# A change to a kernel

A Trainium2 kernel in Tile. Each change is traced through the code before it is run; then its result is given, and at the end why.

## The kernel

This version passes the check below.

~~~python
from contextlib import ExitStack
import concourse.bass as bass
import concourse.tile as tile
from concourse import mybir
from concourse._compat import with_exitstack
F32 = mybir.dt.float32
I32 = mybir.dt.int32
AF = mybir.ActivationFunctionType
ALU = mybir.AluOpType
AX = mybir.AxisListType
P = 128
B, S, D = 8, 112, 512
NT = B * S
TT = NT // P
SP = P - S
ND = D // P
HALF = NT // 2
H, DH = 16, 128
GH = 4
NG = H // GH
M, MC = 375, 125
NM = M // MC
XH, XD = 32, 16
GW = 32
VW = 32
E, TOPK, FF = 8, 2, 352
FCH = ((0, 128), (128, 128), (256, 96))
SH = 704
SL = 64
NE = NT // SL
NU = (NT * TOPK - E) // SL + E
NS = (NU + 1) // 2
NU = 2 * NS
LN_EPS, RMS_EPS = 1e-5, 1e-6
C_ID = 0
C_MASK = C_ID + P
C_TRI = C_MASK + S
C_EO = C_TRI + E * E
C_UP = C_EO + 2
C_STEP = C_UP + P
C_INC = C_STEP + NE
C_TILE = C_INC + E * E
C_SUM = C_TILE + NU
C_END = C_SUM + E
def seq(ap, b):
    if b:
        return ap[..., (b - 1) * P : (b - 1) * P + S]
    axes = " ".join("abcd"[: len(ap.shape) - 1])
    return ap.rearrange(f"{axes} (t i) -> {axes} t i", t=TT)[..., S:]
def like_seq(ap, b):
    if b:
        return ap
    axes = " ".join("abcd"[: len(ap.shape) - 1])
    return ap.rearrange(f"{axes} (t i) -> {axes} t i", t=TT)
@with_exitstack
def decoder_layer(
    ctx: ExitStack, tc: tile.TileContext, x, ctxT, wqk, wv_all, wo, wx, wgate, wsgu, wsd, wegu, wed_a, wed_b, consts, out
):
    nc = tc.nc
    PSUM = bass.MemoryType.PSUM
    cpool = ctx.enter_context(tc.tile_pool(name="const", bufs=1))
    dpool = ctx.enter_context(tc.tile_pool(name="dram", bufs=1, space=bass.MemoryType.DRAM))
    xpool = ctx.enter_context(tc.tile_pool(name="resid", bufs=1))
    lnpool = ctx.enter_context(tc.tile_pool(name="ln", bufs=2))
    wpool = ctx.enter_context(tc.tile_pool(name="weights", bufs=3))
    mm = ctx.enter_context(tc.tile_pool(name="mm", bufs=4, space=PSUM))
    sc = ctx.enter_context(tc.tile_pool(name="sc", bufs=4, space=PSUM))
    attention = ctx.enter_context(ExitStack())
    xnpool = attention.enter_context(tc.tile_pool(name="normed", bufs=1))
    ctxpool = attention.enter_context(tc.tile_pool(name="ctx", bufs=2))
    cst = cpool.tile([P, C_END], F32, name="cst")
    ident = cst[:, C_ID : C_ID + P]
    mask = cst[:S, C_MASK : C_MASK + S]
    tri = cst[:, C_TRI : C_TRI + E * E]
    eps_ln = cpool.tile([P, 1], F32, name="eps_ln")
    nc.vector.memset(eps_ln, LN_EPS)
    eps_rms = cpool.tile([P, 1], F32, name="eps_rms")
    nc.vector.memset(eps_rms, RMS_EPS)
    xs = []
    for t in range(TT):
        r = xpool.tile([P, D], F32, name=f"x{t}")
        (nc.scalar if t % 2 else nc.sync).dma_start(out=r, in_=x[t * P : (t + 1) * P, :])
        xs.append(r)
    nc.gpsimd.dma_start(out=cst, in_=consts)
    gw = cpool.tile([P, ND, GW], F32, name="gw")
    ones = cpool.tile([P, P], F32, name="ones")
    nc.vector.memset(ones, 1.0)
    zeros = cpool.tile([P, D], F32, name="zeros")
    nc.gpsimd.memset(zeros, 0.0)
    slots = dpool.tile([NS * P, D], F32, name="slots")
    routed = dpool.tile([NS * P, D], F32, name="routed")
    def psum(pool, name):
        return pool.tile([P, 512], F32, tag=pool.name, name=name)
    def load_w(pool, src, name):
        t = pool.tile([P, 4, 512], F32, tag="w", name=name)
        nc.sync.dma_start(out=t, in_=src)
        return t
    def load_ctx(b):
        t = ctxpool.tile([P, ND, M], F32, name=f"ctx{b}", tag="ctx")
        with tc.issue_after(first_weights):
            nc.sync.dma_start(out=t, in_=ctxT[b])
        return t
    def ln_begin(name):
        return lnpool.tile([P, TT, 2], F32, tag="mv", name=f"mv_{name}")
    def ln_stats(mv, t):
        st = lnpool.tile([P, 6], F32, tag="st", name="st")
        nc.vector.bn_stats(st, xs[t])
        nc.vector.bn_aggr(mv[:, t, :], st)
    def ln_rstd(mv, lo, hi):
        rs = lnpool.tile([P, TT], F32, tag="rs", name="rs")
        nc.scalar.activation(rs[:, lo:hi], mv[:, lo:hi, 1], AF.Sqrt, bias=eps_ln)
        nc.vector.reciprocal(rs[:, lo:hi], rs[:, lo:hi])
        return rs
    def ln_normed(mv, rs, t):
        xn = lnpool.tile([P, D], F32, tag="xn", name="xn")
        nc.vector.tensor_scalar(xn, xs[t], mv[:, t, 0:1], rs[:, t : t + 1], ALU.subtract, ALU.mult)
        return xn
    def ln_apply(mv, rs, t, xnT):
        xn = ln_normed(mv, rs, t)
        pt = psum(mm, "ln_t")
        for c in range(ND):
            nc.tensor.transpose(pt[:, c * P : (c + 1) * P], xn[:, c * P : (c + 1) * P], ident)
        nc.scalar.copy(xnT[:, :, t * P : (t + 1) * P], pt.rearrange("p (c s) -> p c s", c=ND))
    xn1 = xnpool.tile([P, ND, NT], F32, tag="xnT", name="xn1")
    mv1 = ln_begin("1")
    def norm1(lo, hi):
        for t in range(lo, hi):
            ln_stats(mv1, t)
        return [ln_rstd(mv1, lo, hi)] * (hi - lo)
    rs1 = norm1(0, 2) + norm1(2, 4)
    for t in range(4):
        ln_apply(mv1, rs1[t], t, xn1)
    mv2 = ln_begin("2")
    with ExitStack() as sa:
        wvpool = sa.enter_context(tc.tile_pool(name="weights_vo", bufs=2))
        xcp = sa.enter_context(tc.tile_pool(name="x_sums", bufs=1))
        wcp = sa.enter_context(tc.tile_pool(name="w_sums", bufs=3))
        up = sa.enter_context(tc.tile_pool(name="part", bufs=2))
        qkp = sa.enter_context(tc.tile_pool(name="qk", bufs=1))
        vp = sa.enter_context(tc.tile_pool(name="v", bufs=TT))
        v0p = sa.enter_context(tc.tile_pool(name="v0", bufs=2))
        sp = sa.enter_context(tc.tile_pool(name="soft", bufs=3))
        zp = sa.enter_context(tc.tile_pool(name="z", bufs=1))
        def softmax(b, qT, kT, q0):
            ps = psum(sc, "s")
            for h in range(GH):
                nc.tensor.matmul(
                    like_seq(ps[:S, h * S : (h + 1) * S], b),
                    qT[:, h, (b - 1) * P : (b - 1) * P + S] if b else q0[:, h, :],
                    seq(kT[:, h, :], b),
                    start=True,
                    stop=True,
                )
            s = sp.tile([S, GH, S], F32, tag="s", name="s", bufs=5)
            nc.vector.tensor_tensor(
                s,
                ps[:S, : GH * S].rearrange("q (h p) -> q h p", h=GH),
                mask[:, None, :].to_broadcast([S, GH, S]),
                ALU.add,
            )
            mx = sp.tile([S, GH], F32, tag="mx", name="mx")
            nc.vector.tensor_reduce(mx, s, AX.X, ALU.max)
            nc.vector.tensor_tensor(s, s, mx[:, :, None].to_broadcast([S, GH, S]), ALU.subtract)
            nc.scalar.activation(s, s, AF.Exp, scale=float(DH) ** -0.5)
            sm = sp.tile([S, GH], F32, tag="sm", name="sm")
            nc.vector.tensor_reduce(sm, s, AX.X, ALU.add)
            nc.vector.reciprocal(sm, sm)
            nc.gpsimd.tensor_tensor(s, s, sm[:, :, None].to_broadcast([S, GH, S]), ALU.mult)
            return s
        def turn(s):
            pt = psum(sc, "pT")
            for h in range(GH):
                nc.tensor.transpose(pt[:S, h * S : (h + 1) * S], s[:, h, :], ident[:S, :S])
            sT = sp.tile([S, GH, S], F32, tag="sT", name="sT")
            nc.scalar.copy(sT, pt[:S, : GH * S].rearrange("p (h q) -> p h q", h=GH))
            return sT
        def weighted(b, sT, v, zT):
            pz = psum(sc, "z")
            for h in range(GH):
                nc.tensor.matmul(
                    pz[:, h * S : (h + 1) * S],
                    v[:S, h * DH : (h + 1) * DH],
                    sT[:, h, :],
                    start=True,
                    stop=True,
                )
            nc.vector.tensor_copy(
                seq(zT, b), like_seq(pz[:, : GH * S].rearrange("p (h q) -> p h q", h=GH), b)
            )
        xc = xcp.tile([P, 4, 2, HALF], F32, name="xc")
        def token_sums():
            a11, a12 = xn1[:, 0:2, :HALF], xn1[:, 2:4, :HALF]
            a21, a22 = xn1[:, 0:2, HALF:], xn1[:, 2:4, HALF:]
            nc.vector.tensor_tensor(xc[:, 0], a21, a22, ALU.add)
            nc.vector.tensor_tensor(xc[:, 1], xc[:, 0], a11, ALU.subtract)
            nc.vector.tensor_tensor(xc[:, 2], a11, a21, ALU.subtract)
            nc.vector.tensor_tensor(xc[:, 3], a12, xc[:, 1], ALU.subtract)
        def pair_of_heads(w, h, dst, pool):
            b11, b12 = w[:, h, : D // 2], w[:, h + 1, : D // 2]
            b21, b22 = w[:, h, D // 2 :], w[:, h + 1, D // 2 :]
            t = wcp.tile([P, 4, D // 2], F32, tag="wc", name="wc")
            nc.gpsimd.tensor_tensor(t[:, 0], b12, b11, ALU.subtract)
            nc.gpsimd.tensor_tensor(t[:, 1], b22, t[:, 0], ALU.subtract)
            nc.gpsimd.tensor_tensor(t[:, 2], b22, b12, ALU.subtract)
            nc.gpsimd.tensor_tensor(t[:, 3], b21, t[:, 1], ALU.subtract)
            def product(wt, x):
                ps = psum(pool, "qk")
                for c in range(2):
                    nc.tensor.matmul(
                        ps[:, :HALF], wt[:, c * P : (c + 1) * P], x[:, c, :], start=(c == 0), stop=(c == 1)
                    )
                return ps[:, :HALF]
            def part(name):
                return up.tile([P, HALF], F32, tag=name, name=name)
            lo, hi = dst[:, h : h + 2, :HALF], dst[:, h : h + 2, HALF:]
            p1 = part("p1")
            nc.scalar.copy(p1, product(b11, xn1[:, 0:2, :HALF]))
            u2 = part("u2")
            nc.vector.tensor_tensor(u2, product(t[:, 1], xc[:, 1]), p1, ALU.add)
            p5 = part("p5")
            nc.scalar.copy(p5, product(t[:, 0], xc[:, 0]))
            u3 = part("u3")
            nc.vector.tensor_tensor(u3, product(t[:, 2], xc[:, 2]), u2, ALU.add)
            nc.gpsimd.tensor_tensor(hi[:, 1, :], p5, u3, ALU.add)
            nc.gpsimd.tensor_tensor(p5, p5, u2, ALU.add)
            nc.vector.tensor_tensor(lo[:, 0, :], product(b21, xn1[:, 2:4, :HALF]), p1, ALU.add)
            nc.vector.tensor_tensor(hi[:, 0, :], product(t[:, 3], xn1[:, 2:4, HALF:]), u3, ALU.add)
            nc.vector.tensor_tensor(lo[:, 1, :], product(b22, xc[:, 3]), p5, ALU.add)
        for g in range(NG):
            if g == 0:
                wq, wk = (wpool.tile([P, 4, 512], F32, tag="w", name=f"w{i}_0") for i in range(2))
                for h in range(GH):
                    for i, w in enumerate((wq, wk)):
                        nc.sync.dma_start(out=w[:, h, :], in_=wqk[i, g][:, h, :])
            else:
                wq, wk = (load_w(wpool, wqk[i, g], f"w{i}_{g}") for i in range(2))
            wv = load_w(wvpool, wv_all[g], f"w2_{g}")
            wog = wvpool.tile([P, 4, 512], F32, tag="w", name=f"wo_{g}")
            load = nc.sync.dma_start(out=wog, in_=wo[g])
            if g == 0:
                first_weights = load.ins
                with tc.issue_after(first_weights):
                    nc.sync.dma_start(out=gw, in_=wgate)
                    nc.sync.dma_start(
                        out=slots.rearrange("(j p) d -> p j d", p=P),
                        in_=zeros[:, None, :].to_broadcast([P, NS, D]),
                    )
            qT = qkp.tile([P, GH, NT], F32, tag="qT", name="qT")
            kT = qkp.tile([P, GH, NT], F32, tag="kT", name="kT")
            zT = zp.tile([P, GH, NT], F32, tag="zT", name="zT")
            for h in range(0, GH, 2):
                for w, dst, pool in ((wq, qT, mm), (wk, kT, sc)):
                    if g == 0 and h == 0 and dst is qT:
                        for half in range(2):
                            cols = bass.ds(half * HALF, HALF)
                            for i in range(2):
                                ps = psum(mm, "qk")
                                for c in range(ND):
                                    nc.tensor.matmul(
                                        ps[:, :HALF],
                                        w[:, i, c * P : (c + 1) * P],
                                        xn1[:, c, cols],
                                        start=(c == 0),
                                        stop=(c == ND - 1),
                                    )
                                nc.scalar.copy(dst[:, i, cols], ps[:, :HALF])
                            if half == 0:
                                rs1 = norm1(4, TT)
                                for t in range(4, TT):
                                    ln_apply(mv1, rs1[t - 4], t, xn1)
                                token_sums()
                        continue
                    pair_of_heads(w, h, dst, pool)
            soft, turned, vals = {}, {}, {}
            vals[0] = v0p.tile([S, GH * DH], F32, tag="v0", name="v0")
            def value(t):
                ps = psum(mm, "v")
                for c in range(ND):
                    nc.tensor.matmul(
                        ps, xn1[:, c, t * P : (t + 1) * P], wv[:, c, :], start=(c == 0), stop=(c == ND - 1)
                    )
                vals[t + 1] = vp.tile([P, GH * DH], F32, tag="v", name="v")
                nc.scalar.copy(vals[t + 1], ps)
                nc.sync.dma_start(out=vals[0][t * SP : (t + 1) * SP, :], in_=vals[t + 1][S:, :])
            def project_o(t):
                ps = psum(mm, "o")
                for h in range(GH):
                    nc.tensor.matmul(
                        ps,
                        zT[:, h, t * P : (t + 1) * P],
                        wog[:, h, :],
                        start=(h == 0),
                        stop=(h == GH - 1),
                    )
                nc.vector.tensor_tensor(xs[t], ps, xs[t], ALU.add)
                if g == NG - 1:
                    ln_stats(mv2, t)
            q0 = vp.tile([P, GH, S], F32, tag="q0", name="q0", bufs=1)
            nc.gpsimd.tensor_copy(like_seq(q0, 0), seq(qT, 0))
            for i, b in enumerate((1, 0, 2, 3, 4)):
                soft[b] = softmax(b, qT, kT, q0)
                value(i)
            for i in (5, 6):
                value(i)
            for b in (1, 0):
                turned[b] = turn(soft.pop(b))
            for b in range(1, B):
                if b + 4 < B:
                    soft[b + 4] = softmax(b + 4, qT, kT, q0)
                if b + 1 < B:
                    turned[b + 1] = turn(soft.pop(b + 1))
                weighted(b, turned.pop(b), vals.pop(b), zT)
                if b == 2:
                    weighted(0, turned.pop(0), vals.pop(0), zT)
                elif b > 2:
                    project_o(b - 3)
            project_o(TT - 2)
            project_o(TT - 1)
    mv3 = ln_begin("3")
    xn2 = xnpool.tile([P, ND, NT], F32, tag="xnT", name="xn2")
    xn3pool = ctx.enter_context(tc.tile_pool(name="normed3", bufs=1, side="right"))
    xn3 = xn3pool.tile([P, ND, NT], F32, name="xn3")
    with ExitStack() as xa:
        kvp = xa.enter_context(tc.tile_pool(name="kv", bufs=2))
        v1p = xa.enter_context(tc.tile_pool(name="v1", bufs=1))
        krp = xa.enter_context(tc.tile_pool(name="kraw", bufs=1))
        qp = xa.enter_context(tc.tile_pool(name="xq", bufs=2))
        qtp = xa.enter_context(tc.tile_pool(name="xqT", bufs=2))
        ep = xa.enter_context(tc.tile_pool(name="exp", bufs=5))
        otp = xa.enter_context(tc.tile_pool(name="oT", bufs=2))
        o0p = xa.enter_context(tc.tile_pool(name="oT0", bufs=1))
        op = xa.enter_context(tc.tile_pool(name="xo", bufs=2))
        wxk, wxv, wxq = (load_w(wpool, wx[i], f"wx{i}") for i in range(3))
        ctxs = {0: load_ctx(0)}
        rawk, rawq, keys, queries, turned = {}, {}, {}, {}, {}
        values = [v1p.tile([MC, NM, XH, VW], F32, name=f"v1_{i}") for i in range(2)]
        for v in values:
            nc.gpsimd.memset(v[:, :, :, XD:], 0.0)
            nc.gpsimd.memset(v[:, :, :, XD : XD + 1], 1.0)
        def head_squares(ps, n, dst, sums):
            nc.scalar.copy(dst, ps[:n, :])
            sq = krp.tile([P, 512], F32, tag="sq", name="sq", bufs=2)
            nc.gpsimd.tensor_tensor(sq[:n], dst, dst, ALU.mult)
            nc.vector.tensor_reduce(sums, sq[:n].rearrange("p (h d) -> p h d", h=XH), AX.X, ALU.add)
        def rms_scale(t):
            nc.scalar.activation(t, t, AF.Sqrt, bias=eps_rms[: t.shape[0]], scale=1.0 / XD)
            nc.vector.reciprocal(t, t)
        def project_k(b, m):
            if m == 0:
                rawk[b] = (
                    krp.tile([MC, NM, 512], F32, tag="kraw", name="kraw"),
                    krp.tile([MC, NM, XH], F32, tag="kss", name="kss"),
                )
            k, ss = rawk[b]
            ps = psum(mm, "k")
            for c in range(ND):
                nc.tensor.matmul(
                    ps[:MC, :],
                    ctxs[b][:, c, m * MC : (m + 1) * MC],
                    wxk[:, c, :],
                    start=(c == 0),
                    stop=(c == ND - 1),
                )
            head_squares(ps, MC, k[:, m, :], ss[:, m, :])
        def project_v(b, m):
            ps = psum(mm, "xv")
            for c in range(ND):
                nc.tensor.matmul(
                    ps[:MC, :],
                    ctxs[b][:, c, m * MC : (m + 1) * MC],
                    wxv[:, c, :],
                    start=(c == 0),
                    stop=(c == ND - 1),
                )
            nc.vector.tensor_copy(
                values[b % 2][:, m, :, :XD], ps[:MC, :].rearrange("p (h d) -> p h d", h=XH)
            )
        def project_q(t):
            q = qp.tile([P, 512], F32, tag="q", name="q")
            ss = qp.tile([P, XH], F32, tag="qss", name="qss")
            ps = psum(mm, "q")
            for c in range(ND):
                nc.tensor.matmul(
                    ps,
                    xn2[:, c, t * P : (t + 1) * P],
                    wxq[:, c, :],
                    start=(c == 0),
                    stop=(c == ND - 1),
                )
            head_squares(ps, P, q, ss)
            rawq[t] = (q, ss)
        def normed_q(t):
            q, qss = rawq.pop(t)
            rms_scale(qss)
            q3 = q.rearrange("p (h d) -> p h d", h=XH)
            nc.vector.tensor_tensor(q3, q3, qss[:, :, None].to_broadcast([P, XH, XD]), ALU.mult)
            pt = psum(mm, "qT")
            for c in range(ND):
                nc.tensor.transpose(pt[:, c * P : (c + 1) * P], q[:, c * P : (c + 1) * P], ident)
            nc.scalar.copy(xn2[:, :, t * P : (t + 1) * P], pt.rearrange("p (c s) -> p c s", c=ND))
        def spread_q(b):
            queries[b] = qtp.tile([P, ND, 2, S], F32, tag="qT2", name="qT2")
            for e in range(2):
                nc.vector.tensor_scalar(
                    like_seq(queries[b][:, :, e, :], b),
                    seq(xn2, b),
                    cst[:, C_EO + e : C_EO + e + 1],
                    None,
                    ALU.mult,
                )
        def normed_k(b):
            k, kss = rawk.pop(b)
            rms_scale(kss.rearrange("p m h -> p (m h)"))
            keys[b] = kvp.tile([P, ND, M], F32, tag="kT2", name="kT2")
            for m in range(NM):
                k3 = k[:, m, :].rearrange("p (h d) -> p h d", h=XH)
                nc.vector.tensor_tensor(
                    k3, k3, kss[:, m, :, None].to_broadcast([MC, XH, XD]), ALU.mult
                )
                pt = psum(mm, "kT")
                for c in range(ND):
                    nc.tensor.transpose(
                        pt[:, c * MC : (c + 1) * MC], k[:, m, c * P : (c + 1) * P], ident[:MC, :MC]
                    )
                nc.scalar.copy(
                    keys[b][:, :, m * MC : (m + 1) * MC],
                    pt[:, : ND * MC].rearrange("p (c s) -> p c s", c=ND),
                )
        def exp_scores(b, cp, m):
            e = ep.tile([MC, 2, 4, 2, S], F32, tag="e", name="e")
            strips = [psum(sc, f"xs{j}") for j in range(4)]
            for ci in range(2):
                for j in range(4):
                    rows = slice(32 * j, 32 * j + 32)
                    nc.tensor.matmul(
                        strips[j][:MC, ci * 2 * S : (ci + 1) * 2 * S],
                        keys[b][rows, 2 * cp + ci, m * MC : (m + 1) * MC],
                        queries[b][rows, 2 * cp + ci, :, :],
                        start=True,
                        stop=True,
                    )
            for j in range(4):
                nc.scalar.activation(
                    e[:, :, j, :, :].rearrange("p c e s -> p c (e s)"),
                    strips[j][:MC, : 4 * S].rearrange("p (c f) -> p c f", c=2),
                    AF.Exp,
                    scale=float(XD) ** -0.5,
                )
            return e
        def weigh(b, cp, es):
            ps = psum(mm, "pv")
            v = values[b % 2]
            for g in range(4):
                for m in range(NM):
                    for j in range(4):
                        h = 4 * g + j
                        nc.tensor.matmul(
                            ps[VW * j : VW * (j + 1), g * S : (g + 1) * S],
                            v[:, m, 16 * cp + h, :],
                            es[m][:, h // 8, (h % 8) // 2, h % 2, :],
                            start=(m == 0),
                            stop=(m == NM - 1),
                        )
            if cp == 0:
                if b == 0:
                    turned[0] = o0p.tile([P, 2, 4, S], F32, name="oT0")
                else:
                    turned[b] = otp.tile([P, 2, 4, P], F32, tag="oT", name="oT")
                    nc.gpsimd.tensor_copy(
                        turned[b][:, :, :, S:], turned[0][:, :, :, (b - 1) * SP : b * SP]
                    )
            nc.vector.tensor_copy(
                turned[b][:, cp, :, :S], ps[:, : 4 * S].rearrange("p (g s) -> p g s", g=4)
            )
        def attend(t):
            oT = turned.pop(t + 1)
            for cp in range(2):
                ps = psum(mm, "o_t")
                for g in range(4):
                    nc.tensor.transpose(ps[:, g * P : (g + 1) * P], oT[:, cp, g, :], ident)
                o = ps.rearrange("p (h d) -> p h d", h=16)
                r = op.tile([P, 16, 1], F32, tag="r", name="r")
                nc.vector.reciprocal(r, o[:, :, XD : XD + 1])
                w = op.tile([P, 16, XD], F32, tag="t", name="t")
                nc.vector.tensor_tensor(w, o[:, :, :XD], r.to_broadcast([P, 16, XD]), ALU.mult)
                half = xs[t][:, cp * 256 : (cp + 1) * 256]
                nc.gpsimd.tensor_tensor(half, half, w.rearrange("p h d -> p (h d)"), ALU.add)
            ln_stats(mv3, t)
        for m in range(NM):
            project_k(0, m)
        for lo, hi in ((0, 4), (4, TT)):
            rs2 = ln_rstd(mv2, lo, hi)
            for t in range(lo, hi):
                ln_apply(mv2, rs2, t, xn2)
                if t >= 1:
                    project_q(t - 1)
                if t >= 2:
                    normed_q(t - 2)
        project_q(TT - 1)
        normed_q(TT - 2)
        project_v(0, 0)
        normed_k(0)
        project_v(0, 1)
        normed_q(TT - 1)
        spread_q(0)
        project_v(0, 2)
        pending = None
        for b in range(B):
            for cp in range(2):
                es = []
                for m in range(NM):
                    es.append(exp_scores(b, cp, m))
                    if m == 0 and pending is not None:
                        weigh(*pending)
                    if m == 1 and cp == 0 and b >= 2:
                        attend(b - 2)
                    if b + 1 < B:
                        if cp == 0:
                            if m == 0:
                                ctxs[b + 1] = load_ctx(b + 1)
                            project_k(b + 1, m)
                        else:
                            project_v(b + 1, m)
                pending = (b, cp, es)
            if b + 1 < B:
                spread_q(b + 1)
                if b == 5:
                    rs3 = ln_rstd(mv3, 0, 4)
                normed_k(b + 1)
                if b == 5:
                    for t in range(4):
                        ln_apply(mv3, rs3, t, xn3)
        weigh(*pending)
        attend(TT - 1)
    attention.close()
    with ExitStack() as ff:
        ep = ff.enter_context(tc.tile_pool(name="experts", bufs=1))
        shp = ff.enter_context(tc.tile_pool(name="shared", bufs=1))
        gp = ff.enter_context(tc.tile_pool(name="silu", bufs=2))
        rp = ff.enter_context(tc.tile_pool(name="route", bufs=1))
        tp = ff.enter_context(tc.tile_pool(name="slot", bufs=2))
        hidden = shp.tile([P, 6, NT], F32, name="hidden")
        wex = ep.tile([P, E, ND, 2 * FF], F32, name="wex")
        def load_shared(i):
            w = load_w(wpool, wsgu[i], f"sw{i}")
            return w.rearrange("p c (i k f) -> p c i k f", i=2, k=2)
        def shared_chunk(i, half, w):
            cols = bass.ds(half * HALF, HALF)
            both = []
            for k, pool in ((0, mm), (1, sc))[: 2 if i < 5 else 1]:
                ps = psum(pool, "gu")
                for c in range(ND):
                    nc.tensor.matmul(
                        ps[:, :HALF], w[:, c, i % 2, k, :], xn3[:, c, cols], start=(c == 0), stop=(c == ND - 1)
                    )
                both.append(ps[:, :HALF])
            g = gp.tile([P, HALF], F32, tag="g", name="g")
            if i < 5:
                nc.scalar.activation(g, both[0], AF.Silu)
                nc.vector.tensor_tensor(hidden[:, i, cols], g, both[1], ALU.mult)
                return
            n = P // 2
            gate, up = both[0][:n], both[0][n:]
            low = min(4 * P - half * HALF, HALF)
            nc.scalar.activation(g[:n, :low], gate[:, :low], AF.Silu)
            nc.vector.tensor_tensor(
                hidden[:n, i, half * HALF : half * HALF + low], g[:n, :low], up[:, :low], ALU.mult
            )
            if low < HALF:
                nc.scalar.activation(g[n:, low:], gate[:, low:], AF.Silu)
                nc.vector.tensor_tensor(hidden[n:, i, 4 * P :], g[n:, low:], up[:, low:], ALU.mult)
        part = rp.tile([P, NT], F32, name="part")
        def route():
            for half, copy in ((0, nc.scalar.copy), (1, nc.vector.tensor_copy)):
                cols = bass.ds(half * HALF, HALF)
                pl = psum(mm, "lgT")
                for c in range(ND):
                    nc.tensor.matmul(
                        pl[GW * c : GW * (c + 1), :HALF], gw[:, c, :], xn3[:, c, cols], start=True, stop=True
                    )
                copy(part[:, cols], pl[:, :HALF])
            ps = psum(mm, "lg")
            for t in range(TT):
                nc.tensor.matmul(
                    ps[:, t * E : (t + 1) * E],
                    part[:, t * P : (t + 1) * P],
                    cst[:, C_SUM : C_SUM + E],
                    start=True,
                    stop=True,
                )
            red = rp.tile([P, TT], F32, name="red")
            p = rp.tile([P, TT, E], F32, name="prob")
            lg = ps[:, : TT * E].rearrange("p (b e) -> p b e", b=TT)
            full = [P, TT, E, E]
            def per_token(t):
                return t[:, :, None].to_broadcast([P, TT, E])
            nc.vector.tensor_reduce(red, lg, AX.X, ALU.max)
            nc.vector.tensor_tensor(p, lg, per_token(red), ALU.subtract)
            nc.scalar.activation(p, p, AF.Exp)
            tot = rp.tile([P, TT], F32, name="tot")
            nc.vector.tensor_reduce(tot, p, AX.X, ALU.add)
            nc.vector.reciprocal(tot, tot)
            nc.vector.tensor_tensor(p, p, per_token(tot), ALU.mult)
            other = p[:, :, None, :].to_broadcast(full)
            own = p[:, :, :, None].to_broadcast(full)
            above = rp.tile(full, F32, name="above")
            equal = rp.tile(full, F32, name="equal")
            nc.vector.tensor_tensor(above, other, own, ALU.is_gt)
            nc.vector.tensor_tensor(equal, other, own, ALU.is_equal)
            flat = equal.rearrange("p b i j -> p b (i j)")
            nc.vector.tensor_tensor(flat, flat, tri[:, None, :].to_broadcast([P, TT, E * E]), ALU.mult)
            nc.vector.tensor_tensor(above, above, equal, ALU.add)
            rank = rp.tile([P, TT, E], F32, name="rank")
            nc.vector.tensor_reduce(rank, above, AX.X, ALU.add)
            chosen = rp.tile([P, TT, E], F32, name="chosen")
            nc.vector.tensor_scalar(chosen, rank, float(TOPK), None, ALU.is_lt)
            before = psum(mm, "before")
            count = psum(mm, "count")
            c2 = chosen.rearrange("p b e -> p (b e)")
            nc.tensor.matmul(before[:, : TT * E], cst[:, C_UP : C_UP + P], c2, start=True, stop=True)
            nc.tensor.matmul(count[:, : TT * E], ones, c2, start=True, stop=True)
            run = rp.tile([P, TT + 1, E], F32, name="run")
            nc.vector.memset(run[:, 0, :], 0.0)
            for t in range(TT):
                nc.vector.tensor_tensor(run[:, t + 1, :], run[:, t, :], count[:, t * E : (t + 1) * E], ALU.add)
            steps = rp.tile([P, E, NE], F32, name="steps")
            nc.vector.tensor_tensor(
                steps,
                run[:, TT, :, None].to_broadcast([P, E, NE]),
                cst[:, None, C_STEP : C_STEP + NE].to_broadcast([P, E, NE]),
                ALU.is_gt,
            )
            units = rp.tile([P, E], F32, name="units")
            nc.vector.tensor_reduce(units, steps, AX.X, ALU.add)
            sums = rp.tile([P, E, E], F32, name="sums")
            nc.vector.tensor_tensor(
                sums,
                units[:, None, :].to_broadcast([P, E, E]),
                cst[:, C_INC : C_INC + E * E].rearrange("p (i j) -> p i j", i=E),
                ALU.mult,
            )
            ends = rp.tile([P, E], F32, name="ends")
            nc.vector.tensor_reduce(ends, sums, AX.X, ALU.add)
            first = rp.tile([P, E], F32, name="first")
            nc.vector.tensor_tensor(first, ends, units, ALU.subtract)
            slot = rp.tile([P, TT, E], F32, name="slot")
            nc.vector.tensor_tensor(
                slot, before[:, : TT * E].rearrange("p (b e) -> p b e", b=TT), run[:, :TT, :], ALU.add
            )
            nc.vector.scalar_tensor_tensor(
                slot, first[:, None, :].to_broadcast([P, TT, E]), float(SL), slot, ALU.mult, ALU.add
            )
            at = rp.tile([P, TOPK, TT], I32, name="at")
            share = rp.tile([P, TOPK, TT], F32, name="share")
            for k in range(TOPK):
                mine = rp.tile([P, TT, E], F32, name=f"mine{k}")
                nc.vector.scalar_tensor_tensor(mine, rank, float(k), slot, ALU.is_equal, ALU.mult)
                nc.vector.tensor_reduce(red, mine, AX.X, ALU.add)
                nc.vector.tensor_copy(at[:, k, :], red)
            for t in range(TT):
                scatter(t, at)
            past = rp.tile([1, NU, E], F32, name="past")
            nc.vector.tensor_tensor(
                past,
                ends[:1, None, :].to_broadcast([1, NU, E]),
                cst[:1, C_TILE : C_TILE + NU, None].to_broadcast([1, NU, E]),
                ALU.is_le,
            )
            of = rp.tile([1, NU], F32, name="of")
            nc.vector.tensor_reduce(of, past, AX.X, ALU.add)
            expert = rp.tile([1, NU], I32, name="expert")
            nc.vector.tensor_scalar(expert, of, float(E - 1), None, ALU.min)
            for k in range(TOPK):
                mine = rp.tile([P, TT, E], F32, name=f"prob{k}")
                nc.vector.scalar_tensor_tensor(mine, rank, float(k), p, ALU.is_equal, ALU.mult)
                nc.vector.tensor_reduce(share[:, k, :], mine, AX.X, ALU.add)
            nc.vector.tensor_tensor(tot, share[:, 0, :], share[:, 1, :], ALU.add)
            nc.vector.tensor_scalar(tot, tot, 1e-20, None, ALU.add)
            nc.vector.reciprocal(tot, tot)
            nc.vector.tensor_tensor(share, share, tot[:, None, :].to_broadcast([P, TOPK, TT]), ALU.mult)
            return at, share, expert
        scattered = []
        rows = []
        def normed_row(t):
            pool, tag = ((tp, "xt"), (tp, "y"), (lnpool, "xn"))[t // 2 % 3]
            r = pool.tile([P, D], F32, tag=tag, name=f"row{t}")
            nc.gpsimd.tensor_scalar(
                r, xs[t], mv3[:, t, 0:1], rs3s[t][:, t : t + 1], ALU.subtract, ALU.mult
            )
            rows.append(r)
        def scatter(t, at):
            if t >= 6:
                normed_row(t)
            for k in range(TOPK):
                i = nc.gpsimd.indirect_dma_start(
                    out=slots,
                    out_offset=bass.IndirectOffsetOnAxis(ap=at[:, k, t : t + 1], axis=0),
                    in_=rows[t],
                    in_offset=None,
                )
                for other in scattered:
                    tc.declare_no_dep(i.ins, other.ins, reason="no two rows have the same slot")
                scattered.append(i)
        halves = (slice(0, SL), slice(SL, P))
        flat = xn3.rearrange("p c n -> p (c n)")
        stand = [part[:, : 2 * FF]] + [flat[:, i * 2 * FF : (i + 1) * 2 * FF] for i in range(5)]
        def second(j, c):
            return stand[(j * ND + c) % len(stand)]
        def copy_second(j, chunks):
            if j not in moved:
                moved[j] = nc.vector.value_load(expert[:1, 2 * j + 1 : 2 * j + 2], min_val=0, max_val=E - 1)
            for c in chunks:
                nc.vector.tensor_copy(
                    second(j, c), wex[:, bass.ds(moved[j], 1), c, :].rearrange("p o f -> p (o f)")
                )
        def rows_of(j):
            xt = tp.tile([P, D], F32, tag="xt", name="xt")
            (nc.sync if j < 2 else nc.scalar).dma_start(out=xt, in_=slots[j * P : (j + 1) * P, :])
            return xt
        def turned_rows(j):
            xt = loaded.pop(j)
            pt = psum(mm, "xt_t")
            for c in range(ND):
                nc.tensor.transpose(pt[:, c * P : (c + 1) * P], xt[:, c * P : (c + 1) * P], ident)
            xT = tp.tile([P, ND, P], F32, tag="xT", name="xT")
            nc.scalar.copy(xT, pt.rearrange("p (c s) -> p c s", c=ND))
            if j + 2 < NS:
                loaded[j + 2] = rows_of(j + 2)
            return xT
        def load_down(j):
            wd = down_w[2 * (j % 2) : 2 * (j % 2) + 2]
            for u in range(2):
                e = nc.sync.value_load(expert[:1, 2 * j + u : 2 * j + u + 1], min_val=0, max_val=E - 1)
                if u == 0 or j % 2 == 0:
                    w = wd[u]
                    nc.sync.dma_start(out=w[:, 0:2, :], in_=wed_a[bass.ds(e, 1)].rearrange("o p c d -> (o p) c d"))
                    nc.sync.dma_start(
                        out=w[: FCH[2][1], 2, :], in_=wed_b[bass.ds(e, 1)].rearrange("o p d -> (o p) d")
                    )
                    wd[u] = [w[:, i, :] for i in range(3)]
                else:
                    for i in range(2):
                        nc.sync.dma_start(
                            out=wd[u][i], in_=wed_a[bass.ds(e, 1), :, i].rearrange("o p d -> (o p) d")
                        )
                    nc.sync.dma_start(
                        out=wd[u][2][: FCH[2][1]], in_=wed_b[bass.ds(e, 1)].rearrange("o p d -> (o p) d")
                    )
            return wd
        def gate_up(j, e, xT, gu, chunks):
            for c in chunks:
                for k in range(2):
                    cols = slice(k * FF, (k + 1) * FF)
                    for n, w in (
                        (halves[0], wex[:, bass.ds(e, 1), c, cols].rearrange("p o f -> p (o f)")),
                        (halves[1], second(j, c)[:, cols]),
                    ):
                        nc.tensor.matmul(gu[k][n, :FF], xT[:, c, n], w, start=(c == 0), stop=(c == ND - 1))
        def gated(gu):
            g = tp.tile([P, FF], F32, tag="sg", name="sg")
            nc.scalar.activation(g, gu[0][:, :FF], AF.Silu)
            h = tp.tile([P, FF], F32, tag="sh", name="sh")
            nc.vector.tensor_tensor(h, g, gu[1][:, :FF], ALU.mult)
            return h
        def turn_hidden(h):
            pt = psum(mm, "h_t")
            hT = tp.tile([P, 3, P], F32, tag="hT", name="hT")
            for i, (f0, fn) in enumerate(FCH):
                nc.tensor.transpose(pt[:fn, i * P : (i + 1) * P], h[:, f0 : f0 + fn], ident)
            nc.vector.tensor_copy(hT[:, :2, :], pt[:, : 2 * P].rearrange("p (c s) -> p c s", c=2))
            nc.vector.tensor_copy(hT[: FCH[2][1], 2, :], pt[: FCH[2][1], 2 * P : 3 * P])
            return hT
        def down(j, hT, wd):
            ps = psum(mm, "y")
            for i, (_, fn) in enumerate(FCH):
                for n, w in zip(halves, wd):
                    nc.tensor.matmul(
                        ps[n, :], hT[:fn, i, n], w[i][:fn], start=(i == 0), stop=(i == len(FCH) - 1)
                    )
            y = tp.tile([P, D], F32, tag="y", name="y")
            nc.scalar.copy(y, ps)
            nc.sync.dma_start(out=routed[j * P : (j + 1) * P, :], in_=y)
        def add_routed(t, at, share):
            for k in range(TOPK):
                r = tp.tile([P, D], F32, tag=("xt", "y")[k], name=f"got{k}")
                nc.gpsimd.indirect_dma_start(
                    out=r,
                    out_offset=None,
                    in_=routed,
                    in_offset=bass.IndirectOffsetOnAxis(ap=at[:, k, t : t + 1], axis=0),
                )
                nc.vector.scalar_tensor_tensor(xs[t], r, share[:, k, t : t + 1], xs[t], ALU.mult, ALU.add)
        def finish(tiles):
            ps = [psum(mm, "ys") for _ in tiles]
            for i in range(6):
                for t, p in zip(tiles, ps):
                    n = slice(0, P) if i < 5 else slice(0, P // 2) if t < 4 else slice(P // 2, P)
                    nc.tensor.matmul(
                        p, hidden[n, i, t * P : (t + 1) * P], wsd_t[i // 3][n, i % 3, :], start=(i == 0), stop=(i == 5)
                    )
            for t, p in zip(tiles, ps):
                for k in range(2):
                    cols = slice(k * D // 2, (k + 1) * D // 2)
                    nc.vector.tensor_tensor(xs[t][:, cols], p[:, cols], xs[t][:, cols], ALU.add)
                    nc.sync.dma_start(out=out[t * P : (t + 1) * P, cols], in_=xs[t][:, cols])
        sw = [load_shared(i) for i in range(3)]
        for e in range(E):
            nc.sync.dma_start(out=wex[:, e], in_=wegu[e])
        rs3b = ln_rstd(mv3, 4, TT)
        rs3s = [rs3] * 4 + [rs3b] * (TT - 4)
        shared_chunk(0, 0, sw[0])
        for t in range(4, TT):
            ln_apply(mv3, rs3b, t, xn3)
        for t in range(6):
            normed_row(t)
        shared_chunk(1, 0, sw[0])
        at, share, expert = route()
        for i, half in ((0, 1), (1, 1), *((i, half) for i in range(2, 6) for half in range(2))):
            shared_chunk(i, half, sw[i // 2])
        thirds = [wpool.tile([P, 4, 512], F32, tag="w", name=f"wd{i}") for i in range(3)]
        down_w = [*thirds, [t[:, 3, :] for t in thirds]]
        moved = {}
        copy_second(0, (0, 1))
        loaded = {j: rows_of(j) for j in range(2)}
        ready = {0: turned_rows(0)}
        wds = {0: load_down(0)}
        copy_second(0, (2, 3))
        h = {}
        for j in range(NS + 1):
            if j < NS:
                gu = [psum(sc, "gate"), psum(sc, "up")]
                e = nc.tensor.value_load(expert[:1, 2 * j : 2 * j + 1], min_val=0, max_val=E - 1)
                gate_up(j, e, ready[j], gu, (0, 1))
            if j + 1 < NS:
                copy_second(j + 1, (0, 1))
            if j >= 1:
                hT = turn_hidden(h.pop(j - 1))
            if j + 1 < NS:
                ready[j + 1] = turned_rows(j + 1)
            if j < NS:
                gate_up(j, e, ready[j], gu, (2, 3))
                if j + 1 < NS:
                    copy_second(j + 1, (2,))
                h[j] = gated(gu)
                if j + 1 < NS:
                    copy_second(j + 1, (3,))
            if j >= 1:
                down(j - 1, hT, wds.pop(j - 1))
            if j + 1 < NS:
                wds[j + 1] = load_down(j + 1)
        wsd_t = thirds[:2]
        for i, w in enumerate(wsd_t):
            nc.sync.dma_start(out=w[:, :3, :], in_=wsd[:, 3 * i : 3 * i + 3, :])
        pairs = ((0, 4), (1, 5), (2, 6), (3,))
        for tiles in pairs:
            for t in tiles:
                add_routed(t, at, share)
        for tiles in pairs:
            finish(tiles)
def _constants():
    import numpy as np
    c = np.zeros((P, C_END), np.float32)
    c[:, C_ID : C_ID + P] = np.eye(P)
    c[:S, C_MASK : C_MASK + S] = np.where(np.tril(np.ones((S, S))) > 0, 0.0, -1e10)
    c[:, C_TRI : C_TRI + E * E] = np.tril(np.ones((E, E)), -1).reshape(-1)
    c[:, C_EO] = (np.arange(P) // XD) % 2 == 0
    c[:, C_EO + 1] = (np.arange(P) // XD) % 2 == 1
    c[:, C_UP : C_UP + P] = np.triu(np.ones((P, P)), 1)
    c[:, C_STEP : C_STEP + NE] = SL * np.arange(NE)
    c[:, C_INC : C_INC + E * E] = np.tril(np.ones((E, E))).reshape(-1)
    c[:, C_TILE : C_TILE + NU] = np.arange(NU)
    c[:, C_SUM : C_SUM + E] = np.arange(P)[:, None] % GW == np.arange(E)
    return c
def kernel(**inputs):
    import numpy as np
    import concourse.bacc as bacc
    from concourse.bass_utils import run_bass_kernel_spmd
    a = {k: np.asarray(v) for k, v in inputs.items()}
    def rows_first(w):
        w = np.swapaxes(w, -1, -2)
        w = w.reshape(*w.shape[:-2], -1, P, w.shape[-1])
        return np.swapaxes(w, -3, -2)
    qkv = np.stack([a[f"L0_attn_W_{n}"].reshape(NG, GH * DH, D) for n in "QKV"])
    wo = a["L0_attn_W_O"].reshape(D, NG, GH * DH).transpose(1, 0, 2)
    kv = np.concatenate([a["L0_xattn_Wk"], a["L0_xattn_Wv"]], axis=0)
    wx = np.stack([kv[0::2], kv[1::2], a["L0_xattn_Wq"]])
    sg, su = (a[f"L0_ffn_shared_{n}"] for n in ("gate", "up"))
    sgu = np.stack([sg[:640].reshape(5, P, D), su[:640].reshape(5, P, D)], axis=1).reshape(10 * P, D)
    sgu = np.concatenate([sgu, sg[640:], su[640:], np.zeros((P, D), np.float32)]).reshape(3, 4 * P, D)
    sd = np.zeros((6 * P, D), np.float32)
    sd[:SH] = a["L0_ffn_shared_down"].T
    sd[SH:] = sd[5 * P : SH]
    egu = np.concatenate([a["L0_ffn_expert_gate"], a["L0_ffn_expert_up"]], axis=1)
    ed = a["L0_ffn_expert_down"].transpose(0, 2, 1)
    arrays = {
        "x": np.concatenate([a["x"][1:], a["x"][0].reshape(TT, SP, D)], axis=1).reshape(NT, D),
        "ctxT": rows_first(a["ctx_2048"]),
        "wqk": rows_first(qkv[:2]).reshape(2, NG, P, ND, GH, DH).swapaxes(3, 4).reshape(2, NG, P, GH, D),
        "wv": rows_first(qkv[2]),
        "wo": rows_first(wo),
        "wx": rows_first(wx),
        "wgate": rows_first(np.pad(a["L0_ffn_gate_w"], ((0, GW - E), (0, 0)))),
        "wsgu": rows_first(sgu),
        "wsd": sd.reshape(6, P, D).transpose(1, 0, 2),
        "wegu": rows_first(egu),
        "wed_a": ed[:, :256].reshape(E, 2, P, D).transpose(0, 2, 1, 3),
        "wed_b": ed[:, 256:],
        "consts": _constants(),
    }
    arrays = {f"in_{k}": np.ascontiguousarray(v) for k, v in arrays.items()}
    nc = bacc.Bacc("TRN2", target_bir_lowering=False, num_devices=1)
    args = [
        nc.dram_tensor(k, v.shape, mybir.dt.from_np(v.dtype), kind="ExternalInput").ap()
        for k, v in arrays.items()
    ]
    out = nc.dram_tensor("out_x", (NT, D), F32, kind="ExternalOutput").ap()
    with tile.TileContext(nc) as tc:
        decoder_layer(tc, *args, out)
    r = run_bass_kernel_spmd(nc, [arrays], core_ids=[0])
    y = r.results[0]["out_x"].reshape(TT, P, D)
    return np.concatenate([y[:, S:].reshape(1, S, D), y[:, :S]], axis=0)
~~~

## The check

Each version is built for the chip and then run in the instruction-level simulator with its race detector on. The run must end, and the outputs must be finite and agree with the reference within bounds. A version can fail by a data race, a semaphore race, a deadlock, NaN or inf, wrong values, a read of memory that it has not written, or a refusal by the build. The simulator fills memory that was never written with NaN and refuses most reads of bytes that still belong to an earlier tile. Tile gives a tile its slot at its first write; tiles of one tag take their slots in the order in which the code first writes them, while other ready work may be reordered; a deadlock over slots is found when the kernel is built.

## Change 1, to the kernel above

~~~diff
--- before.py
+++ after.py
@@ -343,8 +343,9 @@
             nc.gpsimd.tensor_tensor(sq[:n], dst, dst, ALU.mult)
             nc.vector.tensor_reduce(sums, sq[:n].rearrange("p (h d) -> p h d", h=XH), AX.X, ALU.add)
         def rms_scale(t):
-            nc.scalar.activation(t, t, AF.Sqrt, bias=eps_rms[: t.shape[0]], scale=1.0 / XD)
-            nc.vector.reciprocal(t, t)
+            nc.gpsimd.tensor_scalar(t, t, XD * RMS_EPS, None, ALU.add)
+            nc.gpsimd.tensor_tensor(t, t, ones[: t.shape[0], : t.shape[1]], ALU.pow)
+            nc.vector.tensor_scalar(t, t, float(XD) ** 0.5, None, ALU.mult)
         def project_k(b, m):
             if m == 0:
                 rawk[b] = (
~~~

### Trace

1. The diff has one hunk, inside `rms_scale(t)`. It removes the ScalarE `AF.Sqrt` activation (bias `eps_rms`, scale 1/XD) and the VectorE `reciprocal`. It adds three in-place instructions: GpSimd `tensor_scalar` adding `XD * RMS_EPS`; GpSimd `tensor_tensor` of `t` with `ones[: t.shape[0], : t.shape[1]]` under `ALU.pow`; VectorE `tensor_scalar` multiplying by `float(XD) ** 0.5`. Tiles touched are `qss`, `kss` and `ones`. No PSUM bank, tag or pool changes.

2. Shapes. `normed_q` passes `qss`, [128, 16], so the second operand is `ones[:128, :16]`. `normed_k` passes `kss.rearrange("p m h -> p (m h)")`, [125, 3·16] = [125, 48], so the operand is `ones[:125, :48]`. `ones` is [128, 128]; both slices fit and match `t`.

3. Engine and memory. Could GpSimd be handed PSUM? `qss` comes from `qp`, `kss` from `krp`, `ones` from `cpool`; all three pools are SBUF. All operands are fp32 and start at partition 0. The Trainium skill does not say whether GpSimd refuses a pow in a two-tensor instruction, so nothing printed shows a refusal.

4. Order. The sums are written by `nc.vector.tensor_reduce(sums, ...)`. GpSimd then adds, GpSimd raises, VectorE multiplies, and VectorE reads `qss` or `kss` in the broadcast product. Is the GpSimd pair exposed? The second instruction reads the same partitions that the first wrote, a dependency on the same tile, which Tile tracks and gives a semaphore. The crossings to and from VectorE are dependencies on the same tile, which Tile tracks and gives semaphores. The removed pair carried no manual waits. Order closes.

5. Initialisation and slots. `nc.vector.memset(ones, 1.0)` writes all of `ones` near the start, in a bufs=1 pool that lives throughout. For `kss`, `project_k(b, 0..2)` fills `ss[:, m, :]` for all three m, so all 48 columns are written before `normed_k(b)`. First reads of every byte are covered, and no new tile asks for a slot.

6. Arithmetic. The removed code gave 1/sqrt(ss/32 + 1e-6), which equals sqrt(32) · (ss + 32e-6)^(-0.5). The added lines have the sum ss + 32e-6 and the factor sqrt(32) = 5.657. The exponent therefore has to be -0.5. What does `ones` hold? Its only write in the printed file is the memset to 1.0, and `route()` uses it as an all-ones matmul operand for `count`. The power is thus 1, and the result is 5.657 · (ss + 32e-6).

7. Numbers. A head with ss = 32 should get scale 1.0; it gets about 181. A head with ss = 6.5 should get about 2.2; it gets about 37. The scale now grows with the sum of squares instead of undoing it, so an element of raw size s becomes about 181·s³. This happens to q for t = 0, 3 and 6 alike, and to k for every b from 0 to 7.

8. Can softmax absorb that? `exp_scores` runs `AF.Exp` with scale 32^-0.5 straight on `strips[j]`, with no maximum subtracted. In the old code each q and k head had norm near sqrt(32), so |q·k|/sqrt(32) stayed at or below about 5.66, and exp was safe. Now, for raw q and k elements near 1, both normed operands reach about 181. The dot product over 32 terms is about 181² · 5.66, and after the scale about 32,800. With raw elements near 0.45, each operand is near 16.6 and the scaled scores have spread near 277. fp32 exp leaves its range above about 88. Positive scores on that scale become +inf.

9. Consequence of inf. `es` feeds `weigh`, whose matmul multiplies by values and by the appended 1.0 column and zero columns: inf · 0 is NaN, and mixed-sign sums give NaN. `attend` then transposes, takes a reciprocal of the denominator and adds the product into `xs[t]`, reaching the residual and the output.

10. Could it remain finite? The query side starts from layer-normed tokens, but the magnitudes of `wx` and `ctxT` are not printed. Only with raw elements well under about 0.3 on both sides would the exponent stay in range; then the attention weights are still unrelated to the reference, giving finite wrong values.

11. Weighing. Order, shapes, memory and initialisation close. The exponent of 1 is certain on every schedule, so a pass is not expected. Which symptom appears depends on input scale: with ordinary weights the unshifted `AF.Exp` should overflow first, during b = 0, before any comparison. The forecast is inf and then NaN, with finite wrong values second.

Verdict before the run: it produces NaN or inf (chance of passing: 3 in 100).

### Result

The version produced NaN or inf.

~~~text
NonfiniteError: dt.float32@xs0_2552_set:[[512, 125], [1, 448]]_acted has 1908 nonfinite elements, 3.407142857142857%
~~~

## Trying a fix

Step 6 found it: `ones` makes the exponent 1, not -0.5. The message's `xs0` is `strips[0]`, 125 partitions (`MC`) by 448 columns (`4 * S`); its 1908 nonfinite elements of 56,000 (3.407 percent) are likely the unshifted `AF.Exp` overflow of step 8.

~~~diff
--- before.py
+++ after.py
@@ -75,6 +75,6 @@
     eps_ln = cpool.tile([P, 1], F32, name="eps_ln")
     nc.vector.memset(eps_ln, LN_EPS)
-    eps_rms = cpool.tile([P, 1], F32, name="eps_rms")
-    nc.vector.memset(eps_rms, RMS_EPS)
+    rms_pow = cpool.tile([P, 1], F32, name="rms_pow")
+    nc.vector.memset(rms_pow, -0.5)
     xs = []
     for t in range(TT):
@@ -345,5 +345,7 @@
         def rms_scale(t):
             nc.gpsimd.tensor_scalar(t, t, XD * RMS_EPS, None, ALU.add)
-            nc.gpsimd.tensor_tensor(t, t, ones[: t.shape[0], : t.shape[1]], ALU.pow)
+            nc.gpsimd.tensor_tensor(
+                t, t, rms_pow[: t.shape[0]].to_broadcast([t.shape[0], t.shape[1]]), ALU.pow
+            )
             nc.vector.tensor_scalar(t, t, float(XD) ** 0.5, None, ALU.mult)
         def project_k(b, m):
~~~

The exponent becomes -0.5, so the three lines give sqrt(32) · (ss + 32e-6)^(-0.5), the removed formula, and scaled scores return to about 5.66 at most. `rms_pow` takes the place of the unused `eps_rms` at the same size, and `ones` stays 1.0 for `count`. The base is positive. The remaining risks are the broadcast second operand under `ALU.pow` and small rounding differences that could move a close routing choice; both look slight. Chance of passing: 90 in 100.

The patched version passed the check.

The pass confirms the exponent: the patch cures the fault, adds no order beyond the data's own, and gives up nothing of the change; the patched version was not run on a chip. The forecast's "sqrt(32) · (ss + 32e-6)^(-0.5)" and "about 5.66" are false: `XH, XD = 32, 16` makes them 4 · (ss + 16e-6)^(-0.5) and about 4.

## Why change 1 failed

The power form of a reciprocal root takes its exponent from an operand, so that operand has to hold -0.5 when it is read. The rule comes from the code's arithmetic. Before the change, `AF.Sqrt` and `reciprocal` fixed the exponent by themselves and kept scaled scores within about 4, which is what lets `exp_scores` subtract no maximum.

A chip would be harmed too (not run): the normalisation is wrong on any machine, whether or not each exponential ends as inf.

The trace in hindsight. The forecast was right, and by the real cause. Step 6 decided it, by asking what `ones` holds; step 8 carried it to the unshifted `AF.Exp`. Steps 6 to 8 take the head size to be 32, which is false: the code has `XH, XD = 32, 16`, so there are 32 heads of 16 elements. Steps 2 and 5 swap the two as well: `qss` is [128, 32], `kss` opens to [125, 96], and it is 96 columns, not 48, that `project_k` fills; the slices of `ones` still fit and match, so the conclusions of those two steps hold. The added term is 16e-6 and the factor is 4. A head with ss = 16 should get scale 1.0 and gets 64; one with ss = 6.5 should get about 1.57 and gets 26; an element of raw size s becomes about 64·s³. The exponential's scale is 16^-0.5, and the old scores stayed at or below about 4. Raw elements near 1 give scaled scores near 4,100, not 32,800, and raw elements near 0.45 give a spread near 34, not 277, so there most positive scores would not overflow. Step 10's bound of about 0.3 rests on the same mistake. The direction of the argument stands, since the exponent is 1 either way, and the patched version, which sets it to -0.5, passed.

The failing run makes it likely that the inputs are large enough to overflow, which was step 10's doubt. Step 9's NaN in `weigh` was likely not reached, since the message names a score tile. "during b = 0" is likely, not shown by the message. Step 8's element sizes were assumed examples, because the weights are not printed.

To carry over. When a square root and reciprocal are replaced by a power, check the value held by the exponent operand from its last write, then follow the wrong scale to any exponential that subtracts no maximum.
